# A change to a kernel

A Trainium2 kernel in raw Bass. Each change is traced through the code before it is run; then its result is given, and at the end why.

## The inputs

From the reference program:

~~~python
kernel_name = 'mk_gnn_preln_d2_gnn_r32_90ce99'
~~~

The reference program's inputs, by name, type and shape:

~~~text
x: float32 [3125, 128]
src: int32 [53125]
dst: int32 [53125]
edge_attr_64: float32 [53125, 64]
edge_weight: float32 [53125]
L0_gnn_W_lin: float32 [128, 128]
L0_gnn_b_lin: float32 [128]
L0_gnn_W_edge: float32 [64, 128]
L0_gnn_b_edge: float32 [128]
L1_gnn_W1: float32 [128, 128]
L1_gnn_b1: float32 [128]
L1_gnn_W2: float32 [128, 128]
L1_gnn_b2: float32 [128]
~~~

## The kernel

This version passes the check below. Parts that the changes do not touch are left out, as marked.

~~~python
from contextlib import ExitStack
import concourse.bass as bass
from concourse import mybir
F32 = mybir.dt.float32
BF16 = mybir.dt.bfloat16
I32 = mybir.dt.int32
ALU = mybir.AluOpType
ACT = mybir.ActivationFunctionType
P = 128
BANK = 512
def build_graph_layers(nc, x, src, dst, edge_attr, edge_weight, W_lin, b_lin, W_edge, b_edge,
                       W1, b1, W2, b2, out):
    N, D = x.shape
    E, DE = edge_attr.shape
    T = -(-N // P)
    NP = T * P
    NR = N - (T - 1) * P
    C = -(-E // P)
    ER = E - (C - 1) * P
    K = 4
    PL = C // K
    LROW = K * P
    LR = E - (PL - 1) * LROW
    DX = DE + 2
    NB = -(-NP // BANK)
    EPS = 1e-5
    assert C % K == 0 and PL <= P and D == P and DX <= P
    TC = T + 1
# ... lines 29 to 37 left out
    wmat = nc.dram_tensor("wmat", [NP, NP], F32, kind="Internal").ap()
    with ExitStack() as ctx:
        def sb(name, shape, dt=F32):
            return ctx.enter_context(nc.sbuf_tensor(name, shape, dt))
        def sem(name):
            return ctx.enter_context(nc.semaphore(name))
        def psum(name, shape, dt=F32):
            return ctx.enter_context(nc.psum_tensor(name, shape, dt))
        x_sb = sb("x_sb", [P, T, D])
        z_sb = sb("z_sb", [P, T, D])
        sumT = sb("sumT", [P, NP])
        edge_buf = sb("edge_buf", [P, 2 * T * DX])
        edgeT = edge_buf[:, 0:NP]
# ... lines 51 to 53 left out
        wslot = arena[:, :].rearrange("p (k n) -> p k n", k=4)
# ... lines 55 to 63 left out
        edge_acc = sb("edge_acc", [P, T, DX])
# ... lines 65 to 68 left out
        hslot = sb("hslot", [P, 4, D])
# ... lines 70 to 84 left out
        parts = [scratch[:, q * (NP // 2):(q + 1) * (NP // 2)].bitcast(BF16) for q in range(2)]
# ... lines 86 to 89 left out
        before = sb("before", [P, C])
# ... lines 91 to 99 left out
        erow = sb("erow", [P, 2, DX])
        gath = sb("gath", [P, 2, D])
        msg = sb("msg", [P, 2, D])
        wl = sb("wl", [P, D])
        we = sb("we", [P, D])
        be = sb("be", [P, D])
        w1 = sb("w1", [P, D])
        w2 = sb("w2", [P, D])
        b1s = sb("b1s", [P, D])
        b2s = sb("b2s", [P, D])
        stats = sb("stats", [P, T, 6])
        mv = sb("mv", [P, T, 2])
        std = sb("std", [P, T])
        rstd = sb("rstd", [P, T])
# ... lines 114 to 119 stand in the diff
        x_in = sem("x_in")
        lists_in = sem("lists_in")
        weights_in = sem("weights_in")
        pads_set = sem("pads_set")
# ... lines 124 to 126 left out
        bias_sum = sem("bias_sum")
# ... lines 128 to 145 left out
        ln_std = sem("ln_std")
        z_ready = sem("z_ready")
# ... lines 148 to 164 left out
        edge_added = sem("edge_added")
        row_ready = sem("row_ready")
        parts_ready = sem("parts_ready")
        h_ready = sem("h_ready")
        row_summed = sem("row_summed")
        last_added = sem("last_added")
        last_taken = sem("last_taken")
        w_out = [sem(f"w_out{k}") for k in range(2)]
        w_stored = sem("w_stored")
        edge_t = sem("edge_t")
        w_in = [sem(f"w_in{k}") for k in range(4)]
        w_used = sem("w_used")
        sum_done = sem("sum_done")
# ... lines 178 to 183 stand in the diff
        out_done = sem("out_done")
        dve_chain = sem("dve_chain")
        pool_turn = sem("pool_turn")
        HALF = C // 2
        ZT = T // 2 + 1
        FIRST = 1
        ZL = T - 1 - FIRST * NSTG
        WEIGHED = range(2, TC, 3)
        BY_ACT = TC - len(WEIGHED)
        STORES = 4
        PIECES = [3, 5, 7, 9, 11, 13, 15, 17, 19, 21, 23, 24]
        PIECE = 6 * BANK // len(PIECES)
        def upper_half(ap):
# ... lines 197 to 202 stand in the diff
        def build_tiles(eng, body):
            for par in range(2):
                body(0, par)
            with eng.Fori(1, T // 2) as tt:
                for par in range(2):
                    body(tt, par)
            body(T // 2, 0)
        @block.sync
        def _(sp):
# ... lines 212 to 221 left out
            sp.dma_start(x_sb[:, 0:T - 1, :], x[0:(T - 1) * P, :].rearrange("(t p) f -> p t f", p=P)).then_inc(x_in, 16)
            sp.wait_ge(pads_set, 6)
            sp.dma_start(x_sb[0:NR, T - 1, :], x[(T - 1) * P:N, :]).then_inc(x_in, 16)
# ... lines 225 to 229 left out
            sp.dma_start(wl[:, :], W_lin).then_inc(weights_in, 16)
            sp.dma_start(w1[:, :], W1).then_inc(weights_in, 16)
            sp.dma_start(w2[:, :], W2).then_inc(weights_in, 16)
            sp.dma_start(we[0:DE, :], W_edge).then_inc(weights_in, 16)
            sp.dma_start(we[DE:DE + 1, :], b_lin.rearrange("(a d) -> a d", a=1)).then_inc(weights_in, 16)
            sp.dma_start(be[DE:DE + 1, :], b_edge.rearrange("(a d) -> a d", a=1)).then_inc(weights_in, 16)
            sp.dma_start(b1s[:, :], b1.rearrange("(a d) -> a d", a=1).broadcast_to([P, D])).then_inc(weights_in, 16)
            sp.dma_start(b2s[:, :], b2.rearrange("(a d) -> a d", a=1).broadcast_to([P, D])).then_inc(weights_in, 16)
            fast = sorted_fits(sp)
            with sp.If(fast):
                def stage_load(unit, k, last=False):
                    row = unit * (UNIT * P) + k * (STG * P)
                    if last:
# ... lines 243 to 245 left out
                        sp.dma_start(stage[0:ER, k, STG - 1, 0:DE], edge_attr[(C - 1) * P:E, :]).then_inc(stage_in[k], 16)
                    else:
                        sp.dma_start(stage[:, k, :, 0:DE],
                                     edge_attr[bass.ds(row, STG * P), :].rearrange("(c p) f -> p c f", p=P)).then_inc(stage_in[k], 16)
                    sp.dma_start(stage[:, k, :, DE:REC],
                                 metaX[:, bass.ds(unit * UNIT + k * STG, STG), :]).then_inc(stage_in[k], 16)
# ... lines 252 to 270 left out
                def load_records(t, par):
                    sp.wait_ge(diag_taken, t + 1)
                    at = records[bass.ds(t * (P * TC), P * TC), :].rearrange("(p j) r -> p j r", p=P)
# ... lines 274 to 276 left out
                with sp.Fori(0, (T - 3) // 2) as tt:
# ... lines 278 to 281 left out
                for k in range(NSTG):
                    sp.wait_ge(scattered[k], (UNITS - 1) * 16 * STG)
                    stage_load(UNITS - 1, k, last=(k == NSTG - 1))
                load_records(T - 3, (T - 3) % 2)
                for k in range(NSTG):
                    sp.wait_ge(scattered[k], UNITS * 16 * STG)
                for t in (T - 2, T - 1):
                    load_records(t, t % 2)
# ... lines 290 to 303 stand in the diff
                sp.wait_ge(gen_consts, 2)
                with sp.Fori(0, HALF - 1) as i:
                    for k in range(2):
                        sp.wait_ge(chunk_done, 2 * i + k + 1)
                        sp.dma_start(erow[:, k, 0:DE], edge_attr[bass.ds(i * (2 * P) + k * P, P), :]).then_inc(erow_in[k], 16)
                sp.wait_ge(chunk_done, C - 1)
                sp.dma_start(erow[:, 0, 0:DE], edge_attr[(C - 2) * P:(C - 1) * P, :]).then_inc(erow_in[0], 16)
                sp.wait_ge(chunk_done, C)
                sp.dma_start(erow[0:ER, 1, 0:DE], edge_attr[(C - 1) * P:E, :]).then_inc(erow_in[1], 16)
# ... lines 313 to 325 stand in the diff
            pool.memset(listI[:, 1, :], N - 1).then_inc(pads_set, 1)
            pool.memset(listF[:, 2, :], 0.0).then_inc(pads_set, 1)
            pool.iota(iotaF[:, :], [[1, P]], base=0, channel_multiplier=0,
                      allow_small_or_imprecise_dtypes=True).then_inc(pool_consts, 1)
# ... lines 330 to 332 left out
            pool.memset(x_sb[:, T - 1, :], 0.0).then_inc(pads_set, 1)
            pool.memset(we[:, :], 0.0).then_inc(pads_set, 1)
# ... lines 335 to 337 left out
            pool.memset(edge_acc[:, :, :], 0.0).then_inc(pool_consts, 1)
            fast = sorted_fits(pool)
            with pool.If(fast):
# ... lines 341 to 345 left out
                def scatter_units(first, end):
                    with pool.Fori(first, end) as n:
                        for k in range(NSTG):
                            pool.wait_ge(stage_in[k], n * 32 + 32)
                            pool.sem_inc(pool_turn, 1)
# ... lines 351 to 362 left out
            with pool.Else():
                pool.iota(iota_n, [[1, NP]], base=0, channel_multiplier=0,
                          allow_small_or_imprecise_dtypes=True).then_inc(gen_consts, 1)
                pool.memset(erow[:, :, :], 1.0).then_inc(gen_consts, 1)
                for r in range(3):
                    pool.wait_ge(table_out, 16 * (r + 1))
                    with pool.Fori(0, HALF) as i:
                        for k in range(2):
                            pool.wait_ge(idx_ready, 2 * i + k + 1 + r * C)
                            pool.wait_ge(msg_ready, 2 * i + k + 1 + r * C)
                            pool.sem_inc(pool_turn, 1)
                            pool.indirect_dma_start(
                                out=gath[:, k, :], out_offset=None, in_=table[:, :],
                                in_offset=bass.IndirectOffsetOnAxis(ap=slotI[:, k, :], axis=0)).then_inc(gath_in[k], 16)
        @block.scalar
# ... lines 378 to 386 stand in the diff
                def weigh(tt, u):
                    s, j = u % 4, u % TC
                    if j in WEIGHED:
                        return
                    act.wait_ge(ohd_ready, tt * (2 * TC) + u + 1)
                    act.activation(ohw[:, s, :], ohs[:, s, :], ACT.Copy,
                                   scale=rec[:, (u // TC) % 2, j, DE + 1:DE + 2]).then_inc(ohw_ready, 1)
                AHEAD = 2
                def take_last(t):
                    act.wait_ge(last_added, t)
                    act.activation(last_row[:, :], work[0][:, 3 * P:4 * P], ACT.Copy).then_inc(last_taken, 1)
                def store_row(tt, par, q):
                    if q == 0:
                        act.wait_ge(row_ready, tt * 2 + (par + 1))
                    cols = slice(q * NP // STORES, (q + 1) * NP // STORES)
                    act.dma_start(wmat[bass.ds(tt * (2 * P) + par * P, P), cols], rows[:, par, 1, cols]).then_inc(w_out[par], 16)
                def tile(tt, par):
                    t = tt * 2 + par
                    first = isinstance(tt, int) and tt == 0 and par == 0
                    before_ = (tt, 0) if par else (tt - 1, 1)
                    for j in range(TC):
# ... lines 408 to 410 left out
                        if j == 0:
                            act.wait_ge(row_summed, t + 1)
                            act.wait_ge(edge_added, t + 1)
                        if j % 4 == 2 and j // 4 < STORES and not first:
                            store_row(*before_, j // 4)
                        if j == TC - 1:
                            if not first:
                                act.wait_ge(w_out[1 - par], before_[0] * (16 * STORES) + 16 * STORES)
                            continue
                        act.wait_ge(built, tt * (2 * TC) + (u + 5))
                        if j == 4 and not first:
                            take_last(tt * 2 + par)
                        act.activation(rows[:, par, :, j * P:(j + 1) * P],
                                       work[j % 2][:, 0:2 * P].rearrange("p (m n) -> p m n", m=2), ACT.Copy)
                        act.activation(edge_row[:, par, j, :], work[j % 2][:, 2 * P:2 * P + DX], ACT.Copy).then_inc(evac, 1)
                for u in range(AHEAD):
                    weigh(0, u)
                build_tiles(act, tile)
                for q in range(STORES):
# ... lines 430 to 468 stand in the diff
            pe.wait_ge(pool_consts, 6)
            pe.wait_ge(lists_f, 2)
            for f in range(3):
                for k in range(K):
                    mm = pe.transpose(acc[:, f * BANK + k * PL:f * BANK + (k + 1) * PL],
                                      listF[0:PL, f, k * P:(k + 1) * P], ident[0:PL, 0:PL])
            mm.then_inc(lists_t, 1)
            pe.wait_ge(oh_src_ready, 1)
            tot = acc[0:T, 7 * BANK:7 * BANK + C]
            for j in range(T):
                mm = pe.matmul(tot, pick[:, T - 1 - j:2 * T - 1 - j], oh_src[:, j, :], start=(j == 0), stop=(j == T - 1))
            mm.then_inc(tot_done, 1)
            G = 5
            pairs = acc[0:G * T, 5 * BANK:5 * BANK + G * T].rearrange("p (c j) -> p c j", c=G)
            src_by_chunk = oh_src.rearrange("p j c -> p c j")
            def count_pairs(lo, hi):
                for q in range(lo, hi):
# ... lines 486 to 498 left out
            mm = pe.matmul(pairs[0:T, 0, :], oh_dst[:, (C - 1) * T:C * T], src_by_chunk[:, C - 1, :],
                           start=False, stop=True, skip_group_check=True)
            mm.then_inc(pairs_done, 1)
            pe.wait_ge(pairs_copied, 1)
            for g in range(G):
                mm = pe.matmul(acc[0:T, 4 * BANK:4 * BANK + T], ident[0:G * T, g * T:(g + 1) * T],
                               cnt[0:G * T, g * T:(g + 1) * T], start=(g == 0), stop=(g == G - 1))
            mm.then_inc(count_done, 1)
# ... lines 507 to 510 left out
            pe.matmul(acc[0:1, 6 * BANK + 64:6 * BANK + 65], bad[:, 2:3], ones_col[:, :], start=True, stop=True).then_inc(bad_done, 1)
            def clear_sums(n, bs):
                for lo, hi in bs:
                    pe.matmul(acc[0:n, lo:hi], zeros[:, 0:n], zeros[:, 0:hi - lo], start=True, stop=False,
                              skip_group_check=True)
            def chunk_sums(r):
                n = DX if r == 0 else P
                clear_sums(n, banks)
                with pe.Fori(0, HALF) as i:
                    for k in range(2):
                        if r == 0:
                            pe.wait_ge(erow_in[k], i * 16 + 16)
                            pe.wait_ge(ew_ready, 2 * i + k + 1)
                            lhs = erow[:, k, :]
                        else:
                            pe.wait_ge(msg_ready, 2 * i + k + 1 + (r - 1) * C + 2)
                            lhs = msg[:, k, :]
                        pe.wait_ge(oh_ready, 2 * i + k + 1 + r * C)
                        for lo, hi in banks:
                            mm = pe.matmul(acc[0:n, lo:hi], lhs, onehot[:, k, lo:hi], start=False, stop=False,
                                           skip_group_check=True)
                        mm.then_inc(chunk_done, 1)
                if r >= 2:
                    for t in range(T):
                        mm = pe.matmul(acc[:, t * P:(t + 1) * P], z_sb[:, t, :], ident[:, :], start=False,
                                       stop=False, skip_group_check=True)
                else:
# ... lines 538 to 543 stand in the diff
                pe.sem_inc(row_summed, 2)
                clear_sums(P, banks[:6])
                pe.wait_ge(parts_ready, 1)
                def sum_piece(t, par, lo, hi, out):
                    for q in range(3):
                        mm = pe.matmul(out, parts[q][:, bass.ds(t * P, P)], upper_half(rows[:, par, 0, lo:hi]),
                                       start=(q == 0 and lo == 6 * BANK), stop=(q == 2 and lo == 6 * BANK),
                                       skip_group_check=True)
                    return mm
                def sum_row(t, par, n):
                    if n == 0:
                        pe.wait_ge(row_ready, t + 1)
                    lo = n * PIECE
                    return sum_piece(t, par, lo, lo + PIECE, acc[:, lo:lo + PIECE])
                def sum_row_last(t, par):
                    return sum_piece(t, par, 6 * BANK, NP, work[0][:, 3 * P:4 * P])
                def chunk(tt, par, j):
# ... lines 561 to 575 left out
                    pe.matmul(b[:, 0:P], upper_half(ohd[:, s, :]), upper_half(ohs[:, s, :]), start=True, stop=True,
                              skip_group_check=True)
                    pe.matmul(b[:, P:2 * P], ohd[:, s, :], ohw[:, s, :], start=True, stop=(j < TC - 1),
                              skip_group_check=True)
                    if j == TC - 1:
                        pe.matmul(b[:, P:2 * P], identB[:, :], identB[:, :], start=False, stop=True, skip_group_check=True)
                    pe.matmul(b[:, 2 * P:2 * P + DX], ohs[:, s, :], rec[:, par, j, 0:DX], start=True, stop=True,
                              skip_group_check=True).then_inc(built, 1)
                def tile(tt, par):
                    for j in range(TC):
                        chunk(tt, par, j)
                        if j in PIECES and not (isinstance(tt, int) and tt == 0 and par == 0):
                            mm = sum_row(tt * 2 + (par - 1), 1 - par, PIECES.index(j))
                            if j == PIECES[-1]:
                                mm.then_inc(row_summed, 1)
                build_tiles(pe, tile)
                for n in range(len(PIECES)):
                    sum_row(T - 1, 0, n)
# ... lines 594 to 654 stand in the diff
            def link(ins):
                chain[0] += 1
                ins.then_inc(dve_chain, 1)
# ... lines 658 to 675 stand in the diff
            dve.tensor_scalar(triB[:, :], iotaF[:, :], pcol[:, :], None, ALU.is_gt)
            dve.tensor_scalar(pick[:, :], iotaF[:, 0:2 * T - 1], float(T - 1), None, ALU.is_equal)
            dve.tensor_scalar(spread[:, :, :], iotaF[0:T, 0:T].unsqueeze(2).broadcast_to([T, T, P]), pcol[0:T, :], None,
                              ALU.is_equal)
            dve.tensor_scalar(upto[:, :], iotaF[0:T, 0:T], pcol[0:T, :], None, ALU.is_ge)
            dve.tensor_scalar(sel[:, :], pcol[:, :], float(DE + 1), None, ALU.is_equal)
            dve.tensor_scalar(iotaD[:, :], iotaF[:, :], 1.0, None, ALU.add).then_inc(consts, 1)
# ... lines 683 to 686 left out
            for f in range(3):
                last = dve.tensor_copy(metaP[:, f, :].rearrange("p (l k) -> p l k", k=K),
                                       acc[:, f * BANK:f * BANK + K * PL].rearrange("p (k l) -> p l k", k=K))
            link(last)
            S_HI, D_HI, WR, POS, S_LO, D_LO = range(6)
            for f in range(2):
                last = dve.tensor_copy(ti[:, f, :], metaP[:, f, :])
# ... lines 694 to 701 left out
            for j in range(T):
                last = dve.tensor_scalar(oh_src[:, j, :], shiB[:, :], float(j), None, ALU.is_equal)
            last.then_inc(oh_src_ready, 1)
            for t in range(T):
                last = dve.tensor_scalar(oh_dst.rearrange("p (c t) -> p c t", t=T)[:, :, t], dhiB[:, :], float(t), None, ALU.is_equal)
            last.then_inc(oh_dst_ready, 1)
            earlier = [before[:, :], tf[:, S_LO, :]]
            for e in earlier:
                last = dve.memset(e, 0.0)
# ... lines 711 to 721 left out
            for j in range(T):
# ... lines 723 to 725 left out
                last = dve.copy_predicated(earlier[j % 2], oh_src[:, j, :].bitcast(mybir.dt.uint16),
                                           acc[:, (j % 4) * BANK:(j % 4) * BANK + C])
                last.then_inc(rank_taken, 1)
# ... lines 729 to 751 left out
            G = 5
            dve.wait_ge(pairs_done, 1)
            dve.tensor_copy(cnt[0:G * T, :], acc[0:G * T, 5 * BANK:5 * BANK + G * T]).then_inc(pairs_copied, 1)
# ... lines 755 to 759 left out
            dve.tensor_reduce(rowsum[:, :], acc[0:T, 4 * BANK:4 * BANK + T], mybir.AxisListType.X, ALU.add).then_inc(rowsum_ready, 1)
            link(dve.scalar_tensor_tensor(out=cnt[0:T, 0:T], in0=ident[0:T, 0:T], scalar=-float(P),
                                          in1=acc[0:T, 4 * BANK:4 * BANK + T], op0=ALU.mult, op1=ALU.add))
            link(dve.tensor_reduce(bad[0:T, 1:2], cnt[0:T, 0:T], mybir.AxisListType.X, ALU.max))
            link(dve.tensor_scalar(bad[0:T, 1:2], bad[0:T, 1:2], -float(P), 0.0, ALU.add, ALU.max))
            link(dve.tensor_tensor(bad[:, 2:3], bad[:, 0:1], bad[:, 1:2], ALU.add))
            dve.wait_ge(cum_done, 1)
            link(dve.memset(unitI[:, :], FIRST))
            link(dve.tensor_scalar(unitF[:, :], acc[0:1, 6 * BANK:6 * BANK + T], float(UNIT * P - 1),
                                   float(FIRST * UNIT * P), ALU.add, ALU.max))
# ... lines 770 to 772 left out
            link(dve.tensor_scalar(unitI[:, T + 1:T + 2], unitI[:, ZT:ZT + 1], 1, 0, ALU.subtract, ALU.max))
            dve.tensor_scalar(unitF[:, 0:1], unitI[:, T - 3:T - 2], float(UNITS - 2), None, ALU.is_gt)
            link(dve.tensor_scalar(unitF[:, 1:2], unitI[:, T - 2:T - 1], float(UNITS - 1), None, ALU.is_gt))
            for k in range(2):
                link(dve.tensor_tensor(bad[0:1, 2:3], bad[0:1, 2:3], unitF[:, k:k + 1], ALU.add))
            dve.tensor_tensor(bad[:, 2:3], bad[:, 2:3], bad[:, 3:4], ALU.add).then_inc(bad_ready, 1)
# ... lines 779 to 785 stand in the diff
            def take_slots(n, i, k):
                dve.tensor_copy(slotF[:, k, :], metaP[:, :, bass.ds(2 * i + k, 1)].rearrange("p f a -> p (f a)")).then_inc(ew_ready, 1)
            def one_hot(k):
                dve.tensor_scalar(onehot[:, k, :], iota_n, slotF[:, k, 0:1], None, ALU.is_equal).then_inc(oh_ready, 1)
            def weigh_rows(r):
                with dve.Fori(0, HALF) as i:
                    for k in range(2):
                        n = 2 * i + k + 1
                        dve.wait_ge(chunk_done, n + (r + 1) * C)
                        take_slots(n, i, k)
                        dve.tensor_copy(slotI[:, k, :], metaP[:, 1, bass.ds(2 * i + k, 1)]).then_inc(idx_ready, 1)
                        dve.wait_ge(ew_ready, n + (r + 1) * C)
                        one_hot(k)
                        dve.wait_ge(gath_in[k], i * 16 + 16 + r * HALF * 16)
                        dve.tensor_scalar(msg[:, k, :], gath[:, k, :], ones_col[:, :] if r == 0 else slotF[:, k, 2:3],
                                          None, ALU.mult).then_inc(msg_ready, 1)
            fast = sorted_fits(dve)
            with dve.If(fast):
                dve.memset(sumT[:, 6 * BANK:NP], 0.0)
                dve.wait_ge(z_ready, 1)
                rowsF = z_sb[:, :, :].rearrange("p t f -> p (t f)")
                for q in range(2):
                    link(dve.tensor_copy(parts[q], rowsF))
                    link(dve.tensor_tensor(rowsF, rowsF, parts[q], ALU.subtract))
                dve.tensor_copy(parts[2], rowsF).then_inc(parts_ready, 1)
                dve.sem_inc(diag_taken, 2)
                dve.sem_inc(edge_added, 2)
                dve.sem_inc(last_added, 1)
                def one_hots(tt, u):
                    par, j, s = (u // TC) % 2, u % TC, u % 4
# ... lines 816 to 819 left out
                    dve.tensor_scalar(ohd[:, s, :], iotaD[:, :], r[:, DE + 3:DE + 4], None, ALU.is_equal)
                    ins = dve.tensor_scalar(ohs[:, s, :], iotaF[:, :], r[:, DE + 2:DE + 3], None, ALU.is_equal)
                    if j in WEIGHED:
                        ins = dve.tensor_scalar(ohw[:, s, :], iotaF[:, :], r[:, DE + 2:DE + 3], r[:, DE + 1:DE + 2],
                                                ALU.is_equal, ALU.mult)
                    ins.then_inc(ohd_ready, 1)
                AHEAD = 3
                def tile(tt, par):
                    t = tt * 2 + par
                    for j in range(TC):
                        u = par * TC + j
                        first = isinstance(tt, int) and tt == 0 and par == 0
# ... lines 832 to 842 left out
                    dve.tensor_tensor(dst_, dst_, b[:, 0:2 * P].rearrange("p (m n) -> p m n", m=2),
                                      ALU.add).then_inc(row_ready, 1)
                    at = edge_acc[:, bass.ds(t, 1), :].rearrange("p a f -> p (a f)")
                    dve.wait_ge(edge_added, t + 2)
                    dve.tensor_tensor(at, at, b[:, 2 * P:2 * P + DX], ALU.add).then_inc(diag_taken, 1)
                def add_edges(t, par, second):
                    part = slice(T // 2, T) if second else slice(0, T // 2)
                    if not second:
                        dve.wait_ge(diag_taken, t + 3)
                    ins = dve.tensor_tensor(edge_acc[:, part, :], edge_acc[:, part, :], edge_row[:, par, part, :], ALU.add)
                    if second:
                        ins.then_inc(edge_added, 1)
                def add_last(t):
                    dve.wait_ge(last_taken, t + 1)
                    dve.tensor_tensor(sumT[:, 6 * BANK:NP], sumT[:, 6 * BANK:NP], last_row[:, :],
                                      ALU.add).then_inc(last_added, 1)
                for u in range(AHEAD):
                    one_hots(0, u)
# ... lines 861 to 866 stand in the diff
                dve.wait_ge(gen_consts, 2)
                with dve.Fori(0, HALF) as i:
                    for k in range(2):
                        dve.wait_ge(chunk_done, 2 * i + k + 1)
                        take_slots(0, i, k)
                        dve.tensor_copy(erow[:, k, DE + 1:DX], metaP[:, 2, bass.ds(2 * i + k, 1)])
                        dve.wait_ge(ew_ready, 2 * i + k + 1)
# ... lines 874 to 907 stand in the diff
    import numpy as _np
    import concourse.bacc as _bacc
    from concourse import mybir as _mybir
# ... lines 911 to 921 left out
~~~

## The check

Each version is built for the chip and then run in the instruction-level simulator with its race detector on. The run must end, and the outputs must be finite and agree with the reference within bounds. A version can fail by a data race, a semaphore race, a deadlock, NaN or inf, wrong values, a read of memory that it has not written, or a refusal by the build. The simulator fills memory that was never written with NaN and refuses most reads of bytes that still belong to an earlier tile. The race detector takes semaphore waits and drains, with what follows from them, as order. Queue order serves between TensorE's matmuls and transposes, except in the row-tile case below; on another engine it does not order a compute instruction's write after an earlier compute instruction's read, whatever the distance. It also counts as data races, when nothing orders them, two engines on one PSUM bank and 32-partition quadrant, reads included; two matmuls from different row tiles of one tiling mode into one bank and quadrant; and two Pool instructions in which different Q7 cores both read or both write the same 16 partitions, the cores being counted from each operand's start partition. A wait on an engine's compute instruction covers its earlier compute instructions. Most reads of SBUF or PSUM bytes last written under another tensor's name are refused, padding included.

## Change 1, to the kernel above

~~~diff
--- before.py
+++ after.py
@@ -114,6 +114,7 @@
         deg = sb("deg", [P, T])
         degpos = sb("degpos", [P, T])
         dinv = sb("dinv", [P, T])
+        coef = sb("coef", [P, 2, T])
         sel = sb("sel", [P, 1])
         acc = psum("acc", [P, 8 * BANK])
         work = [acc[:, (6 + q) * BANK:(7 + q) * BANK] for q in range(2)]
@@ -178,6 +179,10 @@
         sum_copied = sem("sum_copied")
         deg_done = sem("deg_done")
         proj_done = sem("proj_done")
+        proj_read = sem("proj_read")
+        stats_taken = sem("stats_taken")
+        coef_ready = sem("coef_ready")
+        z_bank = sem("z_bank")
         deg_safe = sem("deg_safe")
         deg_sqrt = sem("deg_sqrt")
         out_ready = sem("out_ready")
@@ -197,6 +202,17 @@
             return ap.bitcast(BF16).rearrange("p (n h) -> p n h", h=2)[:, :, 1]
         banks = [(b * BANK, min(NP, (b + 1) * BANK)) for b in range(NB)]
         block = ctx.enter_context(nc.Block())
+        def group(g):
+            return range(4 * g, min(T, 4 * g + 4))
+        def weight_tiles(eng, body):
+            body(0, 0)
+            with eng.Fori(0, (T - 5) // 4) as q:
+                for c in range(1, 5):
+                    body(q, c)
+            for c in range((T - 5) // 4 * 4 + 1, T):
+                body(0, c)
+        def slot_of(r, c):
+            return (c + r * T) % 4
         def sorted_fits(eng):
             eng.wait_ge(flag_ready, 1)
             return eng.value_load(flagI[0:1, 0:1], min_val=0, max_val=1)
@@ -290,14 +306,11 @@
                 sp.wait_ge(w_stored, 1)
                 sp.wait_ge(sum_done, 1)
                 for r in range(2):
-                    if r:
-                        sp.wait_ge(w_used, T + 4)
-                    with sp.Fori(0, T // 4) as q:
-                        for k in range(4):
-                            sp.wait_ge(w_used, q * 4 + (k + 1 + r * T))
-                            sp.dma_start(wslot[:, k, :], wmat[bass.ds(q * (4 * P) + k * P, P), :]).then_inc(w_in[k], 16)
-                    sp.wait_ge(w_used, (r + 1) * T)
-                    sp.dma_start(wslot[:, 0, :], wmat[(T - 1) * P:T * P, :]).then_inc(w_in[0], 16)
+                    def load_weights(q, c):
+                        k = slot_of(r, c)
+                        sp.wait_ge(w_used, q * 4 + (c + 1 + r * T))
+                        sp.dma_start(wslot[:, k, :], wmat[bass.ds(q * (4 * P) + c * P, P), :]).then_inc(w_in[k], 16)
+                    weight_tiles(sp, load_weights)
             with sp.Else():
                 for z, n in zip(zeros_out, (ZT, ZL - ZT)):
                     sp.wait_ge(z, 16 * n)
@@ -313,13 +326,17 @@
                 for r in range(3):
                     sp.wait_ge(z_ready, r + 1)
                     if r:
-                        sp.wait_ge(sum_done, r + 1)
+                        sp.wait_ge(sum_done, (r + 1) * NB)
                     sp.dma_start(table.rearrange("(t p) f -> p t f", p=P), z_sb[:, :, :]).then_inc(table_out, 16)
                     sp.wait_ge(table_out, 16 * (r + 1))
-            sp.wait_ge(out_ready, 1)
-            sp.dma_start(out[0:(T - 1) * P, :].rearrange("(t p) f -> p t f", p=P), z_sb[:, 0:T - 1, :]).then_inc(out_done, 16)
-            sp.dma_start(out[(T - 1) * P:N, :], z_sb[0:NR, T - 1, :]).then_inc(out_done, 16)
-            sp.wait_ge(out_done, 32)
+            for g in range(NB):
+                sp.wait_ge(out_ready, g + 1)
+                lo, hi = group(g)[0], group(g)[-1] + 1
+                if hi == T:
+                    sp.dma_start(out[(T - 1) * P:N, :], z_sb[0:NR, T - 1, :]).then_inc(out_done, 16)
+                else:
+                    sp.dma_start(out[lo * P:hi * P, :].rearrange("(t p) f -> p t f", p=P), z_sb[:, lo:hi, :]).then_inc(out_done, 16)
+            sp.wait_ge(out_done, 16 * NB)
         @block.gpsimd
         def _(pool):
             pool.memset(listI[:, 0, :], -1).then_inc(pads_set, 1)
@@ -378,9 +395,9 @@
         def _(act):
             act.wait_ge(ln_var, 1)
             act.activation(std[:, :], std[:, :], ACT.Sqrt).then_inc(ln_std, 1)
-            def copy_sums(done, dstT, n):
-                act.wait_ge(sum_done, done)
-                for lo, hi in banks:
+            def copy_sums(r, dstT, n):
+                for b, (lo, hi) in enumerate(banks):
+                    act.wait_ge(sum_done, r * NB + b + 1)
                     act.activation(dstT[0:n, lo:hi], acc[0:n, lo:hi], ACT.Copy).then_inc(sum_copied, 1)
             fast = sorted_fits(act)
             with act.If(fast):
@@ -430,39 +447,42 @@
                     store_row(T // 2, 0, q)
                 act.wait_ge(row_summed, T + 2)
                 take_last(T)
-                copy_g0 = 6
                 act.wait_ge(sum_done, 1)
-                for lo, hi in banks[:copy_g0]:
-                    act.activation(sumT[:, lo:hi], acc[:, lo:hi], ACT.Copy).then_inc(sum_copied, 1)
-                act.wait_ge(w_out[0], 16 * STORES * (T // 2 + 1))
-                act.sem_inc(w_stored, 1)
-                for g in range(-(-T // 4)):
-                    n = min(4, T - 4 * g)
+                for g, (lo, hi) in enumerate(banks):
+                    if g < NB - 1:
+                        act.activation(sumT[:, lo:hi], acc[:, lo:hi], ACT.Copy).then_inc(sum_copied, 1)
                     act.wait_ge(edge_t, g + 1)
-                    act.activation(edgeT[0:DX, g * BANK:g * BANK + n * P], work[g % 2][0:DX, 0:n * P],
-                                   ACT.Copy).then_inc(sum_copied, 1)
-                act.sem_inc(sum_copied, 2 * NB - copy_g0 - -(-T // 4))
+                    act.activation(edgeT[0:DX, lo:hi], work[g % 2][0:DX, 0:hi - lo], ACT.Copy).then_inc(sum_copied, 1)
+                    if g == 1:
+                        act.wait_ge(w_out[0], 16 * STORES * (T // 2 + 1))
+                        act.sem_inc(w_stored, 1)
+                act.wait_ge(sum_copied, 2 * NB - 1)
+                act.sem_inc(sum_copied, 1)
             with act.Else():
-                copy_sums(1, edgeT, DX)
-                copy_sums(2, sumT, P)
+                copy_sums(0, edgeT, DX)
+                copy_sums(1, sumT, P)
             act.wait_ge(deg_safe, 1)
             act.activation(degpos[:, :], deg[:, :], ACT.Sqrt).then_inc(deg_sqrt, 1)
             act.wait_ge(ln_var, 2)
             act.activation(std[:, :], std[:, :], ACT.Sqrt).then_inc(ln_std, 1)
             for r in range(2):
                 with act.If(fast):
-                    act.wait_ge(z_ready, r + 2)
-                    if r:
-                        act.wait_ge(w_used, T + 4)
-                    def copy_z(t, k, n):
-                        act.wait_ge(w_used, n)
-                        act.activation(hslot[:, k, :], z_sb[:, bass.ds(t, 1), :].rearrange("p a f -> p (a f)"),
-                                       ACT.Copy).then_inc(h_ready, 1)
-                    with act.Fori(0, T // 4) as q:
-                        for k in range(4):
-                            copy_z(q * 4 + k, k, q * 4 + (k + 1 + r * T))
-                    copy_z(T - 1, 0, (r + 1) * T)
-                copy_sums(3 + r, sumT, P)
+                    def scale_rows(q, c):
+                        k, t = slot_of(r, c), q * 4 + c
+                        act.wait_ge(w_used, t + (1 + r * T))
+                        if r == 0:
+                            act.activation(hslot[:, k, :], row_of(x_sb, t), ACT.Relu, bias=coef[:, 1, bass.ds(t, 1)],
+                                           scale=coef[:, 0, bass.ds(t, 1)]).then_inc(h_ready, 1)
+                        else:
+                            act.wait_ge(z_bank, q + (c // 4 + 1))
+                            act.activation(hslot[:, k, :], row_of(z_sb, t), ACT.Relu,
+                                           scale=dinv[:, bass.ds(t, 1)]).then_inc(h_ready, 1)
+                    def row_of(a, t):
+                        return a[:, bass.ds(t, 1), :].rearrange("p a f -> p (a f)")
+                    if r == 0:
+                        act.wait_ge(coef_ready, 1)
+                    weight_tiles(act, scale_rows)
+                copy_sums(2 + r, sumT, P)
         @block.tensor
         def _(pe):
             pe.wait_ge(consts, 1)
@@ -538,6 +558,15 @@
                     mm = pe.matmul(acc[0:n, NP - P:NP], zeros[:, 0:n], zeros[:, 0:P], start=False, stop=False,
                                    skip_group_check=True)
                 mm.then_inc(sum_done, 1)
+                pe.wait_ge(sum_done, r * NB + 1)
+                pe.sem_inc(sum_done, NB - 1)
+            def project(r, g):
+                for t in group(g):
+                    cols = slice(t * P, (t + 1) * P)
+                    mm = pe.matmul(acc[:, cols], sumT[:, cols], (wl, w1, w2)[r][:, :], start=True, stop=(r > 0))
+                    if r == 0:
+                        mm = pe.matmul(acc[:, cols], edgeT[0:DX, cols], we[0:DX, :], start=False, stop=True)
+                mm.then_inc(proj_done, 1)
             fast = sorted_fits(pe)
             with pe.If(fast):
                 pe.sem_inc(built, 4)
@@ -594,61 +623,65 @@
                 pe.wait_ge(evac, T * T)
                 sum_row_last(T - 1, 0).then_inc(row_summed, 1)
                 pe.wait_ge(row_summed, T + 2)
-                pe.sem_inc(sum_done, 1)
-                pe.wait_ge(edge_added, T + 2)
-                for g in range(-(-T // 4)):
-                    if g == 0:
-                        pe.wait_ge(last_added, T + 1)
+                pe.sem_inc(sum_done, 2 * NB)
+                pe.sem_inc(w_used, 4)
+                pe.wait_ge(weights_in, 16 * 8)
+                pe.wait_ge(bias_sum, 1)
+                def turn_edges(g):
                     if g >= 2:
-                        pe.wait_ge(sum_copied, 6 + g - 1)
-                    for t in range(4 * g, min(T, 4 * g + 4)):
+                        pe.wait_ge(sum_copied, 2 * g - 2)
+                    for t in group(g):
                         mm = pe.transpose(work[g % 2][0:DX, (t % 4) * P:(t % 4 + 1) * P], edge_acc[:, t, :], ident[:, :])
                     mm.then_inc(edge_t, 1)
-                pe.wait_ge(edge_t, -(-T // 4))
-                pe.sem_inc(sum_done, 1)
+                pe.wait_ge(edge_added, T + 2)
+                pe.wait_ge(last_added, T + 1)
+                turn_edges(0)
+                for g in range(NB):
+                    if g + 1 < NB:
+                        turn_edges(g + 1)
+                    pe.wait_ge(sum_copied, min(2 * g + 2, 2 * NB - 1))
+                    project(0, g)
             with pe.Else():
                 chunk_sums(0)
                 pe.wait_ge(sum_copied, NB)
                 chunk_sums(1)
-            pe.wait_ge(sum_copied, 2 * NB)
-            for t in range(T):
-                mm = pe.matmul(acc[:, 7 * BANK + t:7 * BANK + t + 1], edgeT[0:DX, t * P:(t + 1) * P], sel[0:DX, :],
-                               start=True, stop=True)
-            mm.then_inc(deg_done, 1)
-            pe.wait_ge(weights_in, 16 * 8)
-            pe.wait_ge(bias_sum, 1)
-            for r in range(3):
-                if r:
+                pe.wait_ge(sum_copied, 2 * NB)
+                for t in range(T):
+                    mm = pe.matmul(acc[:, 7 * BANK + t:7 * BANK + t + 1], edgeT[0:DX, t * P:(t + 1) * P], sel[0:DX, :],
+                                   start=True, stop=True)
+                mm.then_inc(deg_done, 1)
+                pe.wait_ge(weights_in, 16 * 8)
+                pe.wait_ge(bias_sum, 1)
+                for g in range(NB):
+                    project(0, g)
+            for r in range(1, 3):
+                with pe.If(fast):
+                    def weigh_tile(q, c):
+                        k, t = slot_of(r - 1, c), q * 4 + c
+                        before_ = (r - 1) * len(range(k, T, 4))
+                        pe.wait_ge(w_in[k], q * 16 + 16 * (c // 4 + 1 + before_))
+                        pe.wait_ge(h_ready, t + (1 + (r - 1) * T))
+                        for b, (lo, hi) in enumerate(banks):
+                            first = isinstance(q, int) and t == 0
+                            if first:
+                                pe.wait_ge(proj_read, (r - 1) * NB + b + 1)
+                            mm = pe.matmul(acc[:, lo:hi], hslot[:, k, :], wslot[:, k, lo:hi], start=first,
+                                           stop=False, skip_group_check=True)
+                            if isinstance(q, int) and t == T - 1:
+                                mm.then_inc(sum_done, 1)
+                        if not (isinstance(q, int) and t == T - 1):
+                            mm.then_inc(w_used, 1)
+                        else:
+                            pe.wait_ge(sum_done, (r + 2) * NB)
+                            pe.sem_inc(w_used, 1)
+                    weight_tiles(pe, weigh_tile)
+                with pe.Else():
+                    pe.wait_ge(proj_read, r * NB)
                     pe.wait_ge(z_ready, r + 1)
-                    with pe.If(fast):
-                        if r == 1:
-                            pe.sem_inc(w_used, 4)
-                        clear_sums(P, banks)
-                        def w_tile(k, w_at, h_at):
-                            pe.wait_ge(w_in[k], w_at)
-                            pe.wait_ge(h_ready, h_at)
-                            for lo, hi in banks:
-                                mm = pe.matmul(acc[:, lo:hi], hslot[:, k, :], wslot[:, k, lo:hi], start=False,
-                                               stop=False, skip_group_check=True)
-                            return mm
-                        with pe.Fori(0, T // 4) as q:
-                            for k in range(4):
-                                w_tile(k, q * 16 + (16 + (r - 1) * 16 * (T // 4 + (k == 0))),
-                                       q * 4 + (k + 1 + (r - 1) * T)).then_inc(w_used, 1)
-                        mm = w_tile(0, 16 * r * (T // 4 + 1), r * T)
-                        mm.then_inc(w_used, 1)
-                        pe.wait_ge(w_used, r * T + 4)
-                        pe.sem_inc(sum_done, 1)
-                    with pe.Else():
-                        chunk_sums(r + 1)
-                    pe.wait_ge(sum_copied, (r + 2) * NB)
-                w = (wl, w1, w2)[r]
-                for t in range(T):
-                    cols = slice(t * P, (t + 1) * P)
-                    mm = pe.matmul(acc[:, cols], sumT[:, cols], w[:, :], start=True, stop=(r > 0))
-                    if r == 0:
-                        mm = pe.matmul(acc[:, cols], edgeT[0:DX, cols], we[0:DX, :], start=False, stop=True)
-                mm.then_inc(proj_done, 1)
+                    chunk_sums(r + 1)
+                for g in range(NB):
+                    pe.wait_ge(sum_copied, (r + 1) * NB + g + 1)
+                    project(r, g)
         @block.vector
         def _(dve):
             chain = [0]
@@ -658,18 +691,8 @@
                 dve.wait_ge(dve_chain, chain[0])
             def wide(col):
                 return col.unsqueeze(2).broadcast_to([P, T, D])
-            def layer_norm_relu(r):
-                for t in range(T):
-                    last = dve.bn_stats(stats[:, t, :], x_sb[:, t, :])
-                link(last)
-                for t in range(T):
-                    last = dve.bn_aggr(mv[:, t, :], stats[:, t, :])
-                link(last)
+            def variances():
                 dve.tensor_scalar(std[:, :], mv[:, :, 1], EPS, None, ALU.add).then_inc(ln_var, 1)
-                dve.wait_ge(ln_std, r + 1)
-                link(dve.reciprocal(rstd[:, :], std[:, :]))
-                link(dve.tensor_tensor(z_sb[:, :, :], x_sb[:, :, :], wide(mv[:, :, 0]), ALU.subtract))
-                link(dve.tensor_tensor(z_sb[:, :, :], z_sb[:, :, :], wide(rstd[:, :]), ALU.mult))
             dve.wait_ge(pool_consts, 2)
             dve.tensor_scalar(ident[:, :], iotaF[:, :], pcol[:, :], None, ALU.is_equal)
             dve.tensor_scalar(identB[:, :], iotaF[:, :], pcol[:, :], None, ALU.is_equal)
@@ -779,7 +802,17 @@
             dve.wait_ge(bad_done, 1)
             dve.tensor_scalar(flagI[:, :], acc[0:1, 6 * BANK + 64:6 * BANK + 65], 0.0, None, ALU.is_equal).then_inc(flag_ready, 1)
             dve.wait_ge(x_in, 32)
-            layer_norm_relu(0)
+            for t in range(T):
+                last = dve.bn_stats(stats[:, t, :], x_sb[:, t, :])
+            link(last)
+            for t in range(T):
+                last = dve.bn_aggr(mv[:, t, :], stats[:, t, :])
+            link(last)
+            variances()
+            dve.wait_ge(ln_std, 1)
+            link(dve.reciprocal(rstd[:, :], std[:, :]))
+            link(dve.tensor_tensor(z_sb[:, :, :], x_sb[:, :, :], wide(mv[:, :, 0]), ALU.subtract))
+            link(dve.tensor_tensor(z_sb[:, :, :], z_sb[:, :, :], wide(rstd[:, :]), ALU.mult))
             dve.tensor_scalar(z_sb[:, :, :], z_sb[:, :, :], 0.0, None, ALU.max).then_inc(z_ready, 1)
             dve.wait_ge(weights_in, 16 * 8)
             dve.tensor_tensor(we[DE:DE + 1, :], we[DE:DE + 1, :], be[DE:DE + 1, :], ALU.add).then_inc(bias_sum, 1)
@@ -861,6 +894,8 @@
                 build_tiles(dve, tile)
                 for second in range(2):
                     add_edges(T - 1, 0, second)
+                dve.wait_ge(edge_added, T + 2)
+                link(dve.tensor_scalar(deg[:, :], edge_acc[:, :, DE + 1], 1.0, None, ALU.add))
                 add_last(T - 1)
             with dve.Else():
                 dve.sem_inc(chunk_done, 2)
@@ -874,34 +909,66 @@
                         one_hot(k)
                 dve.sem_inc(msg_ready, 2)
                 weigh_rows(0)
-            dve.wait_ge(deg_done, 1)
-            link(dve.tensor_scalar(deg[:, :], acc[:, 7 * BANK:7 * BANK + T], 1.0, None, ALU.add))
+                dve.wait_ge(deg_done, 1)
+                link(dve.tensor_scalar(deg[:, :], acc[:, 7 * BANK:7 * BANK + T], 1.0, None, ALU.add))
             link(dve.tensor_scalar(dinv[:, :], deg[:, :], 0.0, None, ALU.is_gt))
             dve.tensor_scalar(deg[:, :], deg[:, :], 1e-30, None, ALU.max).then_inc(deg_safe, 1)
+            def proj(g):
+                lo, hi = banks[g]
+                return acc[:, lo:hi].rearrange("p (t f) -> p t f", f=D)
+            def of(a, g):
+                return a[:, group(g)[0]:group(g)[-1] + 1, :]
+            for g in range(NB + 1):
+                if g < NB:
+                    dve.wait_ge(proj_done, g + 1)
+                    dve.scalar_tensor_tensor(out=of(x_sb, g), in0=proj(g), scalar=0.0, in1=of(x_sb, g),
+                                             op0=ALU.max, op1=ALU.add).then_inc(proj_read, 1)
+                if g:
+                    dve.wait_ge(proj_read, g)
+                    for t in group(g - 1):
+                        last = dve.bn_stats(stats[:, t, :], x_sb[:, t, :])
+                    last.then_inc(stats_taken, 1)
+                if g > 1:
+                    dve.wait_ge(stats_taken, g - 1)
+                    for t in group(g - 2):
+                        dve.bn_aggr(mv[:, t, :], stats[:, t, :])
+            dve.wait_ge(stats_taken, NB)
+            for t in group(NB - 1):
+                last = dve.bn_aggr(mv[:, t, :], stats[:, t, :])
+            link(last)
+            variances()
             dve.wait_ge(deg_sqrt, 1)
             link(dve.reciprocal(degpos[:, :], degpos[:, :]))
             link(dve.tensor_tensor(dinv[:, :], dinv[:, :], degpos[:, :], ALU.mult))
-            for r in range(3):
-                if r:
-                    with dve.If(1 - fast):
-                        weigh_rows(r)
-                dve.wait_ge(proj_done, r + 1)
-                proj = acc[:, 0:NP].rearrange("p (t f) -> p t f", f=D)
-                if r == 0:
-                    link(dve.scalar_tensor_tensor(out=x_sb[:, :, :], in0=proj, scalar=0.0, in1=x_sb[:, :, :],
-                                                  op0=ALU.max, op1=ALU.add))
-                    layer_norm_relu(1)
-                    link(dve.tensor_scalar(z_sb[:, :, :], z_sb[:, :, :], 0.0, None, ALU.max))
-                    dve.tensor_tensor(z_sb[:, :, :], z_sb[:, :, :], wide(dinv[:, :]), ALU.mult).then_inc(z_ready, 1)
-                    continue
-                bias = (b1s, b2s)[r - 1][:, :].unsqueeze(1).broadcast_to([P, T, D])
-                link(dve.tensor_tensor(z_sb[:, :, :], proj, wide(dinv[:, :]), ALU.mult))
-                link(dve.tensor_tensor(z_sb[:, :, :], z_sb[:, :, :], bias, ALU.add))
-                if r == 1:
-                    link(dve.tensor_scalar(z_sb[:, :, :], z_sb[:, :, :], 0.0, None, ALU.max))
-                    dve.tensor_tensor(z_sb[:, :, :], z_sb[:, :, :], wide(dinv[:, :]), ALU.mult).then_inc(z_ready, 1)
-                else:
-                    dve.tensor_tensor(z_sb[:, :, :], z_sb[:, :, :], x_sb[:, :, :], ALU.add).then_inc(out_ready, 1)
+            dve.wait_ge(ln_std, 2)
+            link(dve.reciprocal(rstd[:, :], std[:, :]))
+            link(dve.tensor_tensor(coef[:, 0, :], rstd[:, :], dinv[:, :], ALU.mult))
+            dve.scalar_tensor_tensor(out=coef[:, 1, :], in0=mv[:, :, 0], scalar=-1.0, in1=coef[:, 0, :],
+                                     op0=ALU.mult, op1=ALU.mult).then_inc(coef_ready, 1)
+            with dve.If(1 - fast):
+                dve.wait_ge(coef_ready, 1)
+                link(dve.tensor_tensor(z_sb[:, :, :], x_sb[:, :, :], wide(coef[:, 0, :]), ALU.mult))
+                link(dve.tensor_tensor(z_sb[:, :, :], z_sb[:, :, :], wide(coef[:, 1, :]), ALU.add))
+                dve.tensor_scalar(z_sb[:, :, :], z_sb[:, :, :], 0.0, None, ALU.max).then_inc(z_ready, 1)
+                weigh_rows(1)
+            bias = (b1s[:, :].unsqueeze(1).broadcast_to([P, T, D]), b2s[:, :].unsqueeze(1).broadcast_to([P, T, D]))
+            def scale_back(r, g):
+                dve.wait_ge(proj_done, r * NB + g + 1)
+                dve.tensor_tensor(of(z_sb, g), proj(g), dinv[:, group(g)[0]:group(g)[-1] + 1].unsqueeze(2)
+                                  .broadcast_to([P, len(group(g)), D]), ALU.mult).then_inc(proj_read, 1)
+                dve.wait_ge(proj_read, r * NB + g + 1)
+            for g in range(NB):
+                scale_back(1, g)
+                dve.tensor_tensor(of(z_sb, g), of(z_sb, g), of(bias[0], g), ALU.add).then_inc(z_bank, 1)
+            with dve.If(1 - fast):
+                dve.wait_ge(z_bank, NB)
+                link(dve.tensor_scalar(z_sb[:, :, :], z_sb[:, :, :], 0.0, None, ALU.max))
+                dve.tensor_tensor(z_sb[:, :, :], z_sb[:, :, :], wide(dinv[:, :]), ALU.mult).then_inc(z_ready, 1)
+                weigh_rows(2)
+            link(dve.tensor_tensor(x_sb[:, :, :], x_sb[:, :, :], bias[1], ALU.add))
+            for g in range(NB):
+                scale_back(2, g)
+                dve.tensor_tensor(of(z_sb, g), of(z_sb, g), of(x_sb, g), ALU.add).then_inc(out_ready, 1)
 _INS = ['x', 'src', 'dst', 'edge_attr_64', 'edge_weight', 'L0_gnn_W_lin', 'L0_gnn_b_lin', 'L0_gnn_W_edge',
         'L0_gnn_b_edge', 'L1_gnn_W1', 'L1_gnn_b1', 'L1_gnn_W2', 'L1_gnn_b2']
 def kernel(**inputs):
~~~

### Trace

1. Diff by hunk.
- Adds SBUF tensor `coef` [P, 2, T].
- Adds semaphores `proj_read`, `stats_taken`, `coef_ready`, `z_bank`.
- Adds helpers `group`, `weight_tiles`, `slot_of`.
- SP: W loads go through `weight_tiles` (`w_used`, `w_in`, `wslot`). The table wait becomes `(r + 1) * NB`. Output leaves in NB DMAs, one per bank.
- ACT: per-bank `copy_sums`, interleaved sumT/edgeT copies, earlier `w_stored`, and `scale_rows` from x_sb or z_sb into `hslot`.
- PE: `chunk_sums` raises `sum_done` by NB. New `project`, `turn_edges` (banks 6 and 7) and `weigh_tile`. The degree matmul moves into Else.
- DVE: `layer_norm_relu` is split up. The degree is computed separately in If and in Else. Banked residual and statistics, `coef`, two `If(1 - fast)` blocks and `scale_back` follow.

2. Sizes. PIECES ends at 24 and `6 * BANK` to NP is one 128-wide piece, so T = 25, NP = 3200, NB = 7, TC = 26. Bank 6 covers columns 3072..3199, and group(6) is tile 24 alone.

3. `weight_tiles`: body(0,0), then q = 0..4 with c = 1..4 gives t = 1..20, then c = 21..24. All 25 tiles appear once. Slot is (c + 25r) % 4. In round 1, t = 0 uses slot 1, last used by round 0's tile 21. The load waits `w_used` >= 26, and starting from 4 that means 22 tiles are done, 0..21. The slot is free.

4. `w_in` values. Round 0, t = 20 (q = 4, c = 4, slot 0): 64 + 16*2 = 96, the sixth load of slot 0. Round 1, t = 0: `before_` = len(range(1,25,4)) = 6, so the wait is 112, the seventh load of slot 1. t = 3, slot 0: before_ = 7, so 128. The counts agree.

5. `sum_done`, fast side: PE adds 14 at once. Round 1's last tile adds 7, reaching 21 = (1+2)*7. ACT's `copy_sums(2, ...)` waits 15..21, and round 2 reaches 28. `w_used` gets its last increment only after the `sum_done` wait, which covers the earlier matmuls.

6. Can ACT and PE block one another over banks 6 and 7? ACT makes two increments per bank for g < 6 and one for g = 6, 13 in all. `turn_edges(2)` waits for 2, which is ACT's edge copy 0. `turn_edges(6)` waits for 10, edge copy 4. `turn_edges(1)` has no wait, so ACT's `edge_t` >= 2 is met. `project(0, 6)` waits for 13, after bank 6 was read. No cycle and no bank overlap appears.

7. W loads now start earlier. Could they overwrite arena bytes still in use? `w_stored` comes after ACT's wait on `edge_t` >= 2. PE reaches those transposes only past `edge_added` >= 27 and `last_added` >= 26, and ACT also waits for `w_out[0]`. Row sums, edge adds and the last add are therefore complete. The arena's other tenants are in left-out lines, but the printed waits cover the printed users.

8. ACT operands: scale and bias are [P, 1] SBUF slices, and the Trainium skill's ScalarE page allows per-partition pointers for both. relu(x*rstd*dinv - mean*rstd*dinv) equals dinv*relu(norm) for dinv >= 0. `coef` is written by DVE before `coef_ready`. `z_bank` is waited at t//4 + 1, matching the bank.

9. DVE's chain needs counting, since `link` calls now stand in branches. The definition is `chain[0] += 1`, `ins.then_inc(dve_chain, 1)`, `dve.wait_ge(dve_chain, chain[0])`. `chain[0]` is a Python count made while both branches are traced, while `dve_chain` rises only for instructions that run. Is each path's count kept equal?

10. Before the change: let the count be n at `dve.If(fast)`. The printed If body holds `link` twice for each of q = 0, 1. The Else body (`chunk_done`, `take_slots`, `one_hot`, `weigh_rows(0)`) holds none, and neither does `weigh_rows(r)` under `If(1 - fast)`. On the fast path Python and hardware both reach n + 4. On the other path hardware would stay at n and the next link would hang. As the earlier version passes, the checked inputs take the fast path. Any further link in left-out If lines would be counted on both sides there.

11. After the change: the If body gains `link(dve.tensor_scalar(deg[:, :], edge_acc[:, :, DE + 1], ...))`, making n + 5 in both counts. The Else body gains `link(dve.tensor_scalar(deg[:, :], acc[:, 7 * BANK:...]...))`. Python counts it as n + 6, but on the fast path it never runs.

12. The next common instruction is `link(dve.tensor_scalar(dinv[:, :], deg[:, :], 0.0, None, ALU.is_gt))`. Python sets `chain[0]` = n + 7 and emits a wait for n + 7. Hardware performs five in the If and this one, so `dve_chain` = n + 6. Does anything else raise it? Only `link` is printed as incrementing `dve_chain`, and neither branch has a balancing `sem_inc`. DVE waits for ever.

13. What follows from it: `deg_safe` is issued after that wait, so ACT stops at `act.wait_ge(deg_safe, 1)`. `proj_read` never rises, so PE stops at `pe.wait_ge(proj_read, 1)` in the first weigh tile. SP never sees `out_ready`. Taking the other path gives no escape: there the skipped If links leave the count behind by five.

14. Further on, the `If(1 - fast)` blocks add two links and then one, widening the gap, though neither is reached.

15. Remaining DVE order: bn_stats waits `proj_read` g, bn_aggr waits `stats_taken`, and `variances` follows a link on the last aggregate. The final write of x_sb comes after `proj_done`, which follows ACT's reads. These hold, but stand behind the stop.

16. Weighing: no race or bad operand was found before the stop. The `dve_chain` mismatch is independent of schedule and lies on the executed path. The forecast is a hang at the `dinv` link, with ACT, PE and SP stalled behind it.

Verdict before the run: it deadlocks (chance of passing: 4 in 100).

### Result

The version deadlocked.

~~~text
DeadlockException: Deadlock detected!
simulate(): machine quiescent with 19 timeline(s) still parked — deadlock:
  core 0 I-1839: parked on SemWait { wait: SyncWait { sync_type: semaphore, id: 179, ant_name: Some("deg_safe"), wait_mode: sem_ge_imm, wait_value: Some(1), wait_reg: None }, receive_overhead_ns: 8 }
  core 0 I-3685: parked on SemWait { wait: SyncWait { sync_type: semaphore, id: 158, ant_name: Some("h_ready"), wait_mode: sem_ge_imm, wait_value: Some(1), wait_reg: None }, receive_overhead_ns: 12 }
  core 0 I-5206: parked on SemWait { wait: SyncWait { sync_type: semaphore, id: 183, ant_name: Some("dve_chain"), wait_mode: sem_ge_imm, wait_value: Some(49), wait_reg: None }, receive_overhead_ns: 7 }
[cut]
~~~

## Trying a fix

Steps 9 to 14 already found it. The message parks DVE on `dve_chain` >= 49, step 12's n + 7 at the `dinv` link, so n = 42 and the count stays at 48. `deg_safe` and `h_ready` >= 1 are ACT and PE waiting behind it; the list is cut.

~~~diff
--- before.py
+++ after.py
@@ -833,4 +833,5 @@
                         dve.tensor_scalar(msg[:, k, :], gath[:, k, :], ones_col[:, :] if r == 0 else slotF[:, k, 2:3],
                                           None, ALU.mult).then_inc(msg_ready, 1)
+            entry = chain[0]
             fast = sorted_fits(dve)
             with dve.If(fast):
@@ -898,5 +899,7 @@
                 link(dve.tensor_scalar(deg[:, :], edge_acc[:, :, DE + 1], 1.0, None, ALU.add))
                 add_last(T - 1)
+                dve.sem_inc(dve_chain, 1)
             with dve.Else():
+                dve.sem_inc(dve_chain, chain[0] - entry)
                 dve.sem_inc(chunk_done, 2)
                 dve.wait_ge(gen_consts, 2)
@@ -946,5 +949,7 @@
             dve.scalar_tensor_tensor(out=coef[:, 1, :], in0=mv[:, :, 0], scalar=-1.0, in1=coef[:, 0, :],
                                      op0=ALU.mult, op1=ALU.mult).then_inc(coef_ready, 1)
-            with dve.If(1 - fast):
+            with dve.If(fast):
+                dve.sem_inc(dve_chain, 2)
+            with dve.Else():
                 dve.wait_ge(coef_ready, 1)
                 link(dve.tensor_tensor(z_sb[:, :, :], x_sb[:, :, :], wide(coef[:, 0, :]), ALU.mult))
@@ -961,5 +966,7 @@
                 scale_back(1, g)
                 dve.tensor_tensor(of(z_sb, g), of(z_sb, g), of(bias[0], g), ALU.add).then_inc(z_bank, 1)
-            with dve.If(1 - fast):
+            with dve.If(fast):
+                dve.sem_inc(dve_chain, 1)
+            with dve.Else():
                 dve.wait_ge(z_bank, NB)
                 link(dve.tensor_scalar(z_sb[:, :, :], z_sb[:, :, :], 0.0, None, ALU.max))
~~~

Each path now adds the links of the branch it skips: one after the fast body, the traced fast count at the head of the Else, then two and one for the later slow blocks. The `dinv` link reaches 49, and every link before an added increment has been waited for. The risk is a fault in the banked projection, weighing or output code that the stop hid; its counts and bank order agree when recounted, so a pass is likely. Chance of passing: 85 in 100.

The patched version passed the check.

The run confirms that the fast path ends with matching outputs, in the simulator only, since the patched version was not run on a chip. The patch cures the fault: each `dve.sem_inc(dve_chain, ...)` stands for links that the path skips. It gives up no part of the change and no overlap. The increments on the general path, the count `chain[0] - entry` included, were not run.

## Why change 1 failed

The rule comes from the code: a wait that `link` emits holds a count fixed while Python traces both branches, so on every path the increments up to and including that link's own must bring `dve_chain` to exactly that count.

The earlier kernel had the same `link`, but its printed Else and `If(1 - fast)` bodies held none, which kept the fast path level. A chip would hang too: the Trainium skill's page on debugging hangs lists unsatisfiable semaphore waits as a cause.

The trace in hindsight. The forecast was right, and steps 9 to 12 decided it. One statement in step 13 is false: "PE stops at `pe.wait_ge(proj_read, 1)` in the first weigh tile". `weigh_tile` waits for `h_ready` before `proj_read`, and the message shows `h_ready` >= 1 parked. ACT's stop at `deg_safe` in the same step holds. Step 7 rests partly on left-out arena lines, and step 10 allows for left-out If lines. The patched version's pass bears out the banked order of steps 3 to 8 and 15 for the fast path in the simulator. The general path of step 13 was not run.

To carry over. When a change adds a counted increment-and-wait helper inside a runtime branch, compare the count Python bakes into later waits with the increments each path really executes. Where Python's count runs on through every branch body, one counter shared by branch bodies and common code stays level only if the skipped body adds nothing to it, or if the path taken makes up what the skipped body would have added.
